# A change to a kernel

A Trainium2 kernel in raw Bass. Each change is traced through the code before it is run; then its result is given, and at the end why.

## The inputs

From the reference program:

~~~python
kernel_name = 'mk_hybrid_d1_jaxref_r8_55ced4'
~~~

The reference program's inputs, by name, type and shape:

~~~text
L0_attn_a_x: float32 [8, 256, 256]
L0_attn_a_nu_log: float32 [32]
L0_attn_a_theta_log: float32 [32]
L0_attn_a_B_re: float32 [32, 256]
L0_attn_a_B_im: float32 [32, 256]
L0_attn_a_C_re: float32 [256, 32]
L0_attn_a_C_im: float32 [256, 32]
L0_attn_a_D: float32 [256]
L0_attn_b_Wq: float32 [256, 256]
L0_attn_b_bq: float32 [256]
L0_attn_b_Wk: float32 [256, 256]
L0_attn_b_bk: float32 [256]
L0_attn_b_Wv: float32 [256, 256]
L0_attn_b_bv: float32 [256]
L0_attn_b_Wo: float32 [256, 256]
L0_attn_b_bo: float32 [256]
L0_ffn_W_up: float32 [1024, 256]
L0_ffn_W_gate: float32 [1024, 256]
L0_ffn_W_down: float32 [256, 1024]
~~~

## The kernel

This version passes the check below. Parts that the changes do not touch are left out, as marked.

~~~python
import concourse.bass as bass
from concourse import mybir
from contextlib import ExitStack
def hybrid_block_kernel(nc, x, nu, theta, b_maps, c_maps, dvec,
                        wq, bq, wk, bk, wv, bv, wo, bo, w_up, w_gate, w_down, out):
    F32, F16, BF16, I32 = mybir.dt.float32, mybir.dt.float16, mybir.dt.bfloat16, mybir.dt.int32
    ALU, ACT, AX = mybir.AluOpType, mybir.ActivationFunctionType, mybir.AxisListType
    P = 128
    B, T, D = x.shape
    TT = T // P
    KD = D // P
    FE = w_up.shape[1]
    NE = FE // P
    H = 16
# ... lines 15 to 17 left out
    HG = 4
    NG = H // HG
# ... lines 20 to 29 left out
    Q_PART = (0, 1, 2, 0, 0, 1)
    K_PART = (0, 1, 0, 1, 2, 0)
    NORM_SCALE = (1.0, UP, 1.0, UP)
    ctx = ExitStack()
    with ctx:
        def sb(name, shape, dt):
            return ctx.enter_context(nc.sbuf_tensor(name, shape, dt))
        def sem(name):
            return ctx.enter_context(nc.semaphore(name))
        wu_q = sb("wu_q", [P, KD, FE], F16)
        wg_q = sb("wg_q", [P, KD, FE], F16)
        wd_q = sb("wd_q", [P, NE, D], F16)
# ... lines 42 to 44 left out
        wo_s = sb("wo_s", [P, KD, D], F32)
# ... lines 46 to 70 left out
        k_down = sb("k_down", [P, 2], F32)
# ... lines 72 to 77 left out
        xin = sb("xin", [P, TT, D], F32)
        x1 = sb("x1", [P, TT, D], F32)
        x2 = sb("x2", [P, TT, D], F32)
        x2b = sb("x2b", [P, TT, D], F32)
        x3 = sb("x3", [P, TT, D], F32)
        x4 = sb("x4", [P, TT, D], F32)
        xd = sb("xd", [P, TT, D], F32)
        h = [sb(f"h{n}", [P, TT, D], F32) for n in range(4)]
        stats = sb("stats", [P, 4, TT, 6], F32)
        mv = sb("mv", [P, 4, TT, 2], F32)
        vs = sb("vs", [P, 4, TT], F32)
        rstd = sb("rstd", [P, 4, TT], F32)
        hT = {n: sb(f"h{n}T", [P, KD, T], F32) for n in (0, 2)}
        hT_hi = {n: sb(f"h{n}T_hi", [P, KD, T], F16) for n in (1, 3)}
        hT_lo = {n: sb(f"h{n}T_lo", [P, KD, T], F16) for n in (1, 3)}
        rec = sb("rec", [P, 4, T], F32)
# ... lines 94 to 96 left out
        hid = sb("hid", [P, 2, 2, T], F32)
        hid_hi = sb("hid_hi", [P, NE, T], F16)
        hid_lo = sb("hid_lo", [P, NE, T], F16)
# ... lines 100 to 104 left out
        v_s = sb("v_s", [P, TT, H, 2 * HD], F32)
        nmax = sb("nmax", [P, TT, H], F32)
        nmax_r = sb("nmax_r", [P, TT, H], F32)
        nmax_p = sb("nmax_p", [P, TT, 3, H], BF16)
# ... lines 109 to 111 left out
        rsum = sb("rsum", [P, TT, H], F32)
        o = sb("o", [P, TT, D], F32)
        oT = sb("oT", [P, KD, T], F32)
        absw = [absw0[:, :], pexp[:, :, :].rearrange("p a s -> p (a s)")[:, 0:KD * FE],
                q_even[:, :, :].rearrange("p h t -> p (h t)").bitcast(F32)]
        signs = [sign0[:, :], uT[:, :, :].rearrange("p a t -> p (a t)").bitcast(F16),
                 parts[:, :, :, :].rearrange("p a m t -> p (a m t)")[:, 0:KD * FE].bitcast(F16)]
        q_st, k_st = ([even, w_f[m][:, :].bitcast(BF16).rearrange("p (h t) -> p h t", h=H)]
                      for m, even in enumerate((q_even, k_even)))
        ffn_ps = [ctx.enter_context(nc.psum_tensor(f"ffn_ps{n}", [P, 2, T], F32)) for n in range(3)]
        att_ps = ctx.enter_context(nc.psum_tensor("att_ps", [P, 3, 512], F32))
# ... lines 123 to 128 stand in the diff
        s_wf = [sem(f"ffn_weight{m}_in") for m in range(3)]
        s_const = sem("constants_ready")
        s_abs = sem("weight_abs_sums")
        s_tot = sem("weight_totals")
        s_sgn = [sem(f"ffn_weight{m}_signs") for m in range(3)]
        s_quant = [sem(f"ffn_weight{m}_quantised") for m in range(3)]
# ... lines 135 to 150 left out
        s_st0 = [sem(f"stats{n}_ready") for n in range(4)]
        s_mv = [sem(f"moments{n}_ready") for n in range(4)]
# ... lines 153 to 156 left out
        s_hi = [sem(f"norm{n}T_copied") for n in range(4)]
# ... lines 158 to 165 left out
        s_ug = [sem(f"up_gate{f}_done") for f in range(2)]
        s_th = [sem(f"tanh{f}_done") for f in range(2)]
        s_up1 = [sem(f"gated_up{f}_ready") for f in range(2)]
        s_hid = [sem(f"hidden{f}_ready") for f in range(2)]
        s_hhi = [sem(f"hidden{f}_high_ready") for f in range(2)]
        s_hlo = [sem(f"hidden{f}_low_ready") for f in range(2)]
        s_dn = [sem(f"down{f}_done") for f in range(2)]
# ... lines 173 to 191 left out
        s_ut = sem("heads_turned")
        s_rs = sem("row_sums_inverted")
        s_on = sem("heads_normalised")
        s_ot = sem("attention_turned_back")
        s_oT = sem("attention_ready")
        s_xbo = sem("bias_added")
# ... lines 198 to 203 stand in the diff
            (bu_w[:, :, :, :], b_maps.rearrange("(k p) m n -> p k m n", p=P)),
            (c_w[:, :], c_maps),
            (d_b[:, :], dvec.partition_broadcast(P)),
        ]
        att_weights = [
            (bq_c[:, :], bq), (bk_c[:, :], bk),
# ... lines 210 to 213 left out
            (wo_s[:, :, :], wo.rearrange("(k p) o -> p k o", p=P)),
        ]
        def settled(eng):
            eng.nop(nofuse=True)
        block = ctx.enter_context(nc.Block())
        @block.sync
        def _(sp):
            x_v = x.rearrange("b (t p) d -> b p t d", p=P)
            o_v = out.rearrange("b (t p) d -> b p t d", p=P)
            sp.dma_start(nu_c[:, :], nu).then_inc(s_nu, 16)
            sp.dma_start(th_c[:, :], theta).then_inc(s_nu, 16)
            sp.dma_start(xin[:, :, :], x_v[0]).then_inc(s_x, 16)
            for dst, src in maps:
                sp.dma_start(dst, src).then_inc(s_maps, 16)
            for m, w in enumerate((w_up, w_gate, w_down)):
                sp.dma_start(w_f[m][:, :].rearrange("p (k e) -> p k e", e=w.shape[1]),
                             w.rearrange("(k p) e -> p k e", p=P)).then_inc(s_wf[m], 16)
            for dst, src in att_weights:
                sp.dma_start(dst, src).then_inc(s_w, 16)
            def load_x(q):
                sp.wait_ge(s_xd, q * TT)
                sp.wait_ge(s_h[0], q)
                sp.dma_start(xin[:, :, :], x_v[q]).then_inc(s_x, 16)
            def stack(odd, m, a):
                part = (Q_PART, K_PART)[m]
                for c in range(len(part)):
                    if part[c] == a:
                        rows = (q_st, k_st)[m][odd][c * HD:(c + 1) * HD].rearrange("i (g k) t -> i g (k t)", g=HT)
                        src = parts[:, a, m * KD:(m + 1) * KD, :].rearrange("p k t -> p (k t)")
                        sp.dma_start(rows, src).then_inc(s_st, 16)
            def first_stacks():
                sp.wait_ge(s_down_q, 2)
                for m in range(2):
                    for a in range(3):
                        sp.wait_ge(s_first, m * 4 + (1, 3, 4)[a])
                        stack(0, m, a)
            def stacks(q, odd):
                for a, ready in enumerate((s_p0, s_p1, s_p2)):
                    sp.wait_ge(ready, q)
                    for m in range(2):
                        stack(odd, m, a)
            def max_rows(q, odd):
                sp.wait_ge(s_ms, q + 1)
                for a in range(3):
                    sp.dma_start(q_st[odd][CR + a:CR + a + 1], nmax_t[a * H:(a + 1) * H]).then_inc(s_mr, 16)
            def store(q):
                sp.wait_ge(s_res[1], q + 1)
                sp.dma_start(o_v[q], x4[:, :, :]).then_inc(s_out, 16)
            def first_trip():
                load_x(2)
                sp.wait_ge(s_ones, 1)
                sp.wait_ge(s_quant[1], NE // 2)
                sp.dma_start(k_st[1][CR:CR + 3], k_even[CR:CR + 3]).then_inc(s_odd, 16)
# ... lines 267 to 271 left out
            def trip(b, odd, load=True):
                if load:
                    load_x(b + 3)
                max_rows(b, odd)
                sp.wait_ge(s_lt, b * N2)
                settled(sp)
                stacks(b + 1, 1 - odd)
                store(b - 1)
                sp.wait_ge(s_out, b * 16)
                settled(sp)
            def last_trip(b, odd):
                max_rows(b, odd)
                store(b - 1)
                sp.wait_ge(s_out, b * 16)
            load_x(1)
            first_trip()
            second_trip()
            with nc.sync.Fori(1, B - 4, 2) as b:
                trip(b, 1)
                trip(b + 1, 0)
# ... lines 292 to 299 stand in the diff
            n = [0]
            def link(ins):
                n[0] += 1
                ins.then_inc(s_pprep, 1)
                pool.wait_ge(s_pprep, n[0])
            g.iota(steps_i[:, :], pattern=[[1, T]], base=0, channel_multiplier=0)
# ... lines 306 to 311 left out
            def norm_rstd(n_, q):
                pool.wait_ge(s_mv[n_], q + 1)
                settled(pool)
                g.tensor_scalar(vs[:, n_], mv[:, n_, :, 1], LN_EPS, NORM_SCALE[n_] ** -2,
                                ALU.add, ALU.mult).then_inc(s_vs[n_], 1)
                pool.wait_ge(s_vs[n_], q + 1)
                g.tensor_tensor(rstd[:, n_], vs[:, n_], expo[:, 0:1].to_broadcast([P, TT]),
                                ALU.pow).then_inc(s_rstd[n_], 1)
            def skip(q, apart=False):
                pool.wait_ge(s_h[0], q + 1)
                for t in range(TT):
                    g.tensor_tensor(xd[:, t], h[0][:, t], d_b[:, :], ALU.mult).then_inc(s_dh, 1)
                if apart:
                    pool.wait_ge(s_rec, q * 2 + 2)
                for t in range(TT):
                    pool.wait_ge(s_dh, q * TT + t + 1)
                    g.tensor_tensor(xd[:, t], xd[:, t], xin[:, t], ALU.add).then_inc(s_xd, 1)
            def hidden_low(f, q, u):
                pool.wait_ge(s_hhi[f], q * (NE // 2) + u + 1)
                g.tensor_tensor(hid_lo[:, 2 * u:2 * u + 2], hid[:, u % 2], hid_hi[:, 2 * u:2 * u + 2],
                                ALU.subtract).then_inc(s_hlo[f], 1)
            def quantise_down(u):
# ... lines 334 to 336 left out
                mag, sgn_w = (t.rearrange("p (k e) -> p k e", e=D)[:, at] for t in (absw[2], signs[2]))
                g.tensor_scalar(mag, mag, whalf[:, 2:3], None, ALU.is_gt).then_inc(s_over, 1)
                pool.wait_ge(s_over, u - 1)
                g.tensor_tensor(wd_q[:, at], mag, sgn_w, ALU.mult).then_inc(s_down_q, 1)
            def add_bias(q, first):
# ... lines 342 to 344 left out
                for t in range(TT):
                    ins = g.tensor_tensor(x2b[:, t], x2[:, t], bo_b[:, :], ALU.add)
                ins.then_inc(s_xbo, 1)
            def mask(q, k):
                v = pexp[:, k % 2]
                for m, blocks in enumerate((v[:, 0:HG * T].rearrange("p (h q) -> p h q", h=HG)[:, :, 0:P],
                                            v[:, HG * T:SLOT].rearrange("p (h q) -> p h q", h=HG))):
                    pool.wait_ge(s_exp, q * N2 + 2 * k + m + 1)
                    settled(pool)
# ... lines 354 to 381 left out
            def second_trip():
                add_bias(0, first=True)
                for u in range(1, NE // 2):
# ... lines 385 to 395 left out
            def trip(b, rec=True, load=True):
# ... lines 397 to 402 left out
                if rec:
# ... lines 404 to 416 left out
                if rec:
# ... lines 418 to 429 left out
            first_trip()
            second_trip()
            with nc.gpsimd.Fori(1, B - 3) as b:
                trip(b)
            trip(B - 3, load=False)
# ... lines 435 to 449 stand in the diff
                    act.wait_ge(s_up1[f], q * (NE // 2) + u - 1)
                a.activation(th[:, u % 2], ffn_ps[2 * u % 3][:, :], ACT.Tanh,
                             scale=k_tanh[:, 0:1]).then_inc(s_th[f], 1)
            def high(f, q, u):
                act.wait_ge(s_hid[f], q * (NE // 2) + u + 1)
                a.copy(hid_hi[:, 2 * u:2 * u + 2], hid[:, u % 2]).then_inc(s_hhi[f], 1)
            def swiglu(f, q, us):
                for u in us:
                    tanh(f, q, u)
                    if u:
                        high(f, q, u - 1)
            def biased(q, m):
                act.wait_ge(s_qk, q * 2 + m + 1)
                for t in range(KD):
                    ins = a.activation(qk[:, m * KD + t], att_ps[:, m, t * T:(t + 1) * T], ACT.Identity,
                                       bias=(bq4, bk_c)[m][:, t:t + 1], scale=(HD ** -0.5, 1.0)[m])
                ins.then_inc(s_qkb, 1)
            def max_turned(q):
                act.wait_ge(s_mt, q + 1)
                a.copy(nmax_t[:, :], att_side[0:3 * H, 0:P].bitcast(BF16)).then_inc(s_ms, 1)
            def exp(q, k):
                if k >= 2:
                    act.wait_ge(s_pv, q * NG + k - 1)
                for m, (c0, c1, src) in enumerate((
                        (0, HG * T, att_ps[:, 0:2, :].rearrange("p a b -> p (a b)")),
                        (HG * T, SLOT, att_ps[:, 2, :]))):
                    act.wait_ge(s_lt, q * N2 + 2 * k + m + 1)
                    a.activation(pexp[:, k % 2, c0:c1], src, ACT.Exp).then_inc(s_exp, 1)
            def copy_heads(q, half):
                act.wait_ge(s_pv, q * NG + 2 * half + 2)
                a.copy(uT[:, half], att_side[:, :]).then_inc(s_uc, 1)
            def copy_oT(q):
                act.wait_ge(s_ot, q + 1)
                a.copy(oT[:, :, :], att_ps[:, 2, :].rearrange("p (k t) -> p k t", k=KD)).then_inc(s_oT, 1)
# ... lines 484 to 490 left out
            copy_hT(0, 0)
# ... lines 492 to 507 left out
            copy_hT(1, 0)
# ... lines 509 to 512 left out
            def first_trip():
# ... lines 514 to 529 left out
                copy_hT(1, 1)
                biased(0, 1)
                tanh(0, 1, 0)
                tanh(0, 1, 1)
                high(0, 1, 0)
            def second_trip():
                copy_hT(0, 2)
                swiglu(0, 1, (2, 3))
                high(0, 1, 3)
                copy_hT(2, 1)
                max_turned(0)
                biased(1, 0)
                copy_hT(1, 2)
                biased(1, 1)
                exp(0, 0)
                exp(0, 1)
                tanh(0, 2, 0)
                exp(0, 2)
                copy_heads(0, 0)
                exp(0, 3)
                tanh(0, 2, 1)
                copy_heads(0, 1)
                high(0, 2, 0)
                copy_oT(0)
            def trip(b, rec=True):
                if rec:
                    copy_hT(0, b + 2)
                tanh(0, b + 1, 2)
                high(0, b + 1, 1)
                tanh(0, b + 1, 3)
                copy_hT(3, b - 1)
                high(0, b + 1, 2)
                high(0, b + 1, 3)
                act.wait_ge(s_dn[0], b + 2)
                tanh(1, b - 1, 0)
                copy_hT(2, b + 1)
                tanh(1, b - 1, 1)
                max_turned(b)
                biased(b + 1, 0)
                high(1, b - 1, 0)
                biased(b + 1, 1)
                if rec:
                    copy_hT(1, b + 2)
                exp(b, 0)
                tanh(1, b - 1, 2)
                high(1, b - 1, 1)
                exp(b, 1)
                tanh(1, b - 1, 3)
                exp(b, 2)
                high(1, b - 1, 2)
                copy_heads(b, 0)
                exp(b, 3)
                high(1, b - 1, 3)
                if rec:
                    tanh(0, b + 2, 0)
                copy_heads(b, 1)
                copy_oT(b)
                if rec:
                    tanh(0, b + 2, 1)
                    act.wait_ge(s_dn[1], b)
                    high(0, b + 2, 0)
# ... lines 591 to 610 stand in the diff
            with nc.scalar.Fori(1, B - 2) as b:
# ... lines 612 to 618 stand in the diff
        def _(dve):
            v = nc.vector
            n = [0]
            def link(ins):
                n[0] += 1
                ins.then_inc(s_prep, 1)
                dve.wait_ge(s_prep, n[0])
            def moments(m, q, src):
                for t in range(TT):
                    ins = v.bn_stats(stats[:, m, t], src[:, t])
                ins.then_inc(s_st0[m], 1)
                dve.wait_ge(s_st0[m], q + 1)
                settled(dve)
                for t in range(TT):
                    ins = v.bn_aggr(mv[:, m, t], stats[:, m, t])
                ins.then_inc(s_mv[m], 1)
            def normalise(m, q, src):
                dve.wait_ge(s_rstd[m], q + 1)
                for t in range(TT):
# ... lines 638 to 646 stand in the diff
                v.scalar_tensor_tensor(rec[:, 0], att_side[:, 0:T], col[:, 5:6], cos_t[:, :], ALU.mult, ALU.mult)
                v.scalar_tensor_tensor(rec[:, 1], att_side[:, T:2 * T], col[:, 12:13], sin_t[:, :], ALU.mult,
                                       ALU.mult).then_inc(s_rot, 1)
                dve.wait_ge(s_rot, q * 2 + 1)
                v.tensor_tensor(rec[:, 2], rec[:, 0], rec[:, 1], ALU.add).then_inc(s_rot, 1)
                dve.wait_ge(s_rot, q * 2 + 2)
                v.tensor_tensor_scan(rec[:, 3], decay[:, :], rec[:, 2], 0.0, ALU.mult, ALU.add).then_inc(s_rec, 1)
                dve.wait_ge(s_rec, q * 2 + 1)
                v.tensor_tensor(rec_o[:, :], rec[:, 3], rot_out[:, :], ALU.mult).then_inc(s_rec, 1)
            def residual1(q):
                dve.wait_ge(s_xd, q * TT + TT)
                dve.wait_ge(s_y, q + 1)
                v.tensor_tensor(x1[:, :, :].rearrange("p t d -> p (t d)"), att_side[:, :],
                                xd[:, :, :].rearrange("p t d -> p (t d)"), ALU.add).then_inc(s_x1, 1)
                dve.wait_ge(s_x1, q + 1)
            def hidden(f, q, ks):
                for k in ks:
                    u = k // 2
                    if k % 2 == 0:
                        dve.wait_ge(s_th[f], q * (NE // 2) + u + 1)
                        if u >= 2:
                            dve.wait_ge(s_hlo[f], q * (NE // 2) + u - 1)
                        v.scalar_tensor_tensor(up1[:, u % 2], th[:, u % 2], 1.0, ffn_ps[k % 3][:, :],
                                               ALU.add, ALU.mult).then_inc(s_up1[f], 1)
                    else:
                        dve.wait_ge(s_ug[f], q * NE + k + 1)
                        dve.wait_ge(s_up1[f], q * (NE // 2) + u + 1)
                        v.scalar_tensor_tensor(hid[:, u % 2], up1[:, u % 2], KHID, ffn_ps[k % 3][:, :],
                                               ALU.mult, ALU.mult).then_inc(s_hid[f], 1)
            def ffn_residual(f, q, src, dst):
                dve.wait_ge(s_dn[f], q + 1)
                v.scalar_tensor_tensor(dst[:, :, :].rearrange("p t d -> p (t d)"), ffn_side[:, :], k_down[:, 1:2],
                                       src[:, :, :].rearrange("p t d -> p (t d)"),
                                       ALU.mult, ALU.add).then_inc(s_res[f], 1)
            def take_v(q):
                dve.wait_ge(s_v, q + 1)
                for t in range(TT):
                    ins = v.tensor_tensor(v_s[:, t, :, 0:HD],
                                          att_ps[:, 2, t * D:(t + 1) * D].rearrange("p (h d) -> p h d", h=H),
                                          bv_b[:, :].rearrange("p (h d) -> p h d", h=H), ALU.add)
                ins.then_inc(s_vr, 1)
            def first_parts(m):
# ... lines 689 to 692 left out
                v.tensor_tensor(qk_r[:, ts, :], qk[:, ts, :], parts[:, 0, ts], ALU.subtract).then_inc(s_first, 1)
# ... lines 694 to 696 left out
                v.tensor_tensor(parts[:, 2, ts], qk_r[:, ts, :], parts[:, 1, ts], ALU.subtract).then_inc(s_first, 1)
# ... lines 698 to 703 left out
            def rest1(q):
                dve.wait_ge(s_p0, q)
                v.tensor_tensor(qk_r[:, :, :], qk[:, :, :], parts[:, 0], ALU.subtract).then_inc(s_r1, 1)
            def part2(q):
                dve.wait_ge(s_p1, q)
                v.tensor_tensor(parts[:, 2], qk_r[:, :, :], parts[:, 1], ALU.subtract).then_inc(s_p2, 1)
            def row_max(q, g):
                hs = slice(g * HG, (g + 1) * HG)
                dve.wait_ge(s_s, q * N2 + 2 * g + 1)
                v.tensor_reduce(nmax[:, 1, hs], att_ps[:, 0:2, :].rearrange("p a (h k) -> p (a h) k", k=T), AX.X,
                                ALU.max, negate=True).then_inc(s_max, 1)
                dve.wait_ge(s_s, q * N2 + 2 * g + 2)
                v.tensor_reduce(nmax[:, 0, hs], att_ps[:, 2, :].rearrange("p (h k) -> p h k", k=P), AX.X,
                                ALU.max, negate=True).then_inc(s_max, 1)
            def max_parts(q):
# ... lines 719 to 721 left out
                v.tensor_tensor(nmax_r[:, :, :], nmax[:, :, :], nmax_p[:, :, 0], ALU.subtract).then_inc(s_mp, 1)
# ... lines 723 to 725 left out
                v.tensor_tensor(nmax_p[:, :, 2], nmax_r[:, :, :], nmax_p[:, :, 1], ALU.subtract).then_inc(s_mp, 1)
# ... lines 727 to 736 left out
            def residual3(q, dst):
                dve.wait_ge(s_wo, q + 1)
                dve.wait_ge(s_xbo, q + 1)
                v.tensor_tensor(dst[:, :, :].rearrange("p t d -> p (t d)"), att_side[:, :],
                                x2b[:, :, :].rearrange("p t d -> p (t d)"), ALU.add).then_inc(s_x3, 1)
                dve.wait_ge(s_x3, q + 1)
# ... lines 743 to 748 left out
            v.tensor_scalar(col[:, 2:3], col[:, 0:1], -1.0, -1.0, ALU.mult, ALU.add).then_inc(s_mag, 1)
# ... lines 750 to 754 left out
            v.tensor_scalar(col[:, 4:5], col[:, 11:12], 1.0, 0.0, ALU.add, ALU.max).then_inc(s_omg, 1)
# ... lines 756 to 766 left out
            v.tensor_tensor(turn[:, 0], turn[:, 1], turn[:, 2], ALU.subtract).then_inc(s_phase, 1)
# ... lines 768 to 770 left out
            v.tensor_tensor(turn[:, 1], turn[:, 1], turn[:, 2], ALU.subtract).then_inc(s_phase, 1)
# ... lines 772 to 782 left out
            def quantise(m, us):
                for u in us:
# ... lines 785 to 792 left out
                    v.scalar_tensor_tensor(out, mag, whalf[:, m:m + 1], sgn_w, ALU.is_gt,
                                           ALU.mult).then_inc(s_quant[m], 1)
            recurrence(0)
            threshold(0)
            v.tensor_scalar(k_tanh[:, :], wscale[:, 0:1], 0.5 / UP, None, ALU.mult).then_inc(s_tab, 1)
# ... lines 798 to 809 left out
            v.tensor_scalar(whalf[:, 2:3], wscale[:, 2:3], 0.5, None, ALU.mult).then_inc(s_half, 1)
# ... lines 811 to 840 left out
            def second_trip():
# ... lines 842 to 846 left out
                dve.wait_ge(s_xbo, 1)
# ... lines 848 to 863 left out
                hidden(0, 2, (0,))
                normalise(0, 3, xin)
                hidden(0, 2, (1, 2))
                dve.wait_ge(s_pv, NG)
# ... lines 868 to 870 left out
                hidden(0, 2, (3,))
                residual3(0, x3)
            def trip(b, rec=True, load=True):
                moments(3, b - 1, x3)
                row_max(b, 0)
                normalise(3, b - 1, x3)
                hidden(0, b + 1, (4,))
                row_max(b, 1)
                hidden(0, b + 1, (5,))
                low(3, b - 1)
                hidden(0, b + 1, (6, 7))
                row_max(b, 2)
                if rec:
                    recurrence(b + 2)
                dve.wait_ge(s_xbo, b + 1)
                ffn_residual(0, b + 1, x1, x2)
                dve.wait_ge(s_res[0], b + 2)
                moments(2, b + 1, x2)
                normalise(2, b + 1, x2)
                row_max(b, 3)
                max_parts(b)
                if rec:
                    residual1(b + 2)
                hidden(1, b - 1, (0,))
                if rec:
                    moments(1, b + 2, x1)
                hidden(1, b - 1, (1,))
                if rec:
                    normalise(1, b + 2, x1)
                hidden(1, b - 1, (2, 3))
                part0(b + 1)
                if rec:
                    low(1, b + 2)
                hidden(1, b - 1, (4,))
                rest1(b + 1)
                hidden(1, b - 1, (5,))
                part1(b + 1)
                if load:
                    dve.wait_ge(s_x, b * 16 + 64)
                    moments(0, b + 3, xin)
                hidden(1, b - 1, (6,))
                part2(b + 1)
                hidden(1, b - 1, (7,))
                if rec:
                    dve.wait_ge(s_hlo[1], b * (NE // 2) - 1)
                    hidden(0, b + 2, (0,))
                dve.wait_ge(s_pv, b * NG + NG)
                take_v(b + 1)
                normalise_heads(b, 0)
                normalise_heads(b, 1)
                if load:
                    normalise(0, b + 3, xin)
                if rec:
                    hidden(0, b + 2, (1,))
                    dve.wait_ge(s_hlo[1], b * (NE // 2))
# ... lines 926 to 949 stand in the diff
            second_trip()
            with nc.vector.Fori(1, B - 3) as b:
                trip(b)
# ... lines 953 to 970 stand in the diff
                pe.wait_ge(s_hi[0], q + 1)
                for m in range(2):
                    for c in range(KD):
                        ins = t_.matmul(att_side[:, m * T:(m + 1) * T], bu_w[:, c, m], hT[0][:, c],
                                        start=(c == 0), stop=(c == KD - 1))
                ins.then_inc(s_bu, 1)
            def output_map(q):
                pe.wait_ge(s_rec, q * 2 + 2)
                for t in range(TT):
                    ins = t_.matmul(att_side[:, t * D:(t + 1) * D], rec_o[:, t * P:(t + 1) * P], c_w[:, :],
                                    start=True, stop=True)
                ins.then_inc(s_y, 1)
            def up_gate(f, q, ks, fresh=False):
                m = 2 * f + 1
                if ks[0] == 0:
                    pe.wait_ge(s_hi[m], q + 1)
                    pe.wait_ge(s_lo[m], q + 1)
                for k in ks:
                    u, j = k // 2, k % 2
                    if fresh:
                        pe.wait_ge(s_quant[j], u + 1)
                    if k >= 3 and j:
                        pe.wait_ge(s_up1[f], q * (NE // 2) + u)
                    elif k >= 3:
                        pe.wait_ge(s_hid[f], q * (NE // 2) + u - 1)
                    for e in (2 * u, 2 * u + 1):
                        for c in range(KD):
                            for part, src in enumerate((hT_hi[m], hT_lo[m])):
                                ins = t_.matmul(ffn_ps[k % 3][:, e % 2], (wu_q, wg_q)[j][:, c, e * P:(e + 1) * P],
                                                src[:, c], start=(c == 0 and part == 0),
                                                stop=(c == KD - 1 and part == 1))
                    ins.then_inc(s_ug[f], 1)
            def down(f, q, t, fresh=False):
                for e in range(NE):
                    if fresh and e < NE // 2:
                        pe.wait_ge(s_quant[2], e // 2 + 1)
                    elif fresh:
                        pe.wait_ge(s_down_q, e // 2 - 1)
                    if t == 0 and e in (0, NE - 2):
                        pe.wait_ge(s_hlo[f], q * (NE // 2) + NE // 2 - (e == 0))
                    for part, src in enumerate((hid_hi, hid_lo)):
                        ins = t_.matmul(ffn_side[:, t * D:(t + 1) * D], src[:, e, t * P:(t + 1) * P], wd_q[:, e],
                                        start=(e == 0 and part == 0), stop=(e == NE - 1 and part == 1))
                if t == TT - 1:
                    ins.then_inc(s_dn[f], 1)
            def project(q, m):
                pe.wait_ge(s_hi[2], q + 1)
                for t in range(KD):
                    for c in range(KD):
                        ins = t_.matmul(att_ps[:, m, t * T:(t + 1) * T], (wq_s, wk_s)[m][:, c, t * P:(t + 1) * P],
                                        hT[2][:, c], start=(c == 0), stop=(c == KD - 1))
                ins.then_inc(s_qk, 1)
            def project_v(q):
                for t in range(TT):
                    for c in range(KD):
                        ins = t_.matmul(att_ps[:, 2, t * D:(t + 1) * D], hT[2][:, c, t * P:(t + 1) * P],
                                        wv_s[:, c], start=(c == 0), stop=(c == KD - 1))
                ins.then_inc(s_v, 1)
            def scores(q, g, odd):
                if g == 0:
                    pe.wait_ge(s_st, q * ST + ST)
                    pe.wait_ge(s_vr, q + 1)
                else:
                    pe.wait_ge(s_max, q * N2 + 2 * g - 1)
                m2 = causal[:, :].unsqueeze(1).to_broadcast([P, 2, P])
                for j in range(HG // 2):
                    t_.matmul(att_ps[:, j, :].rearrange("p (h k) -> p h k", h=2)[:, :, P:T], ident_b[:, :], m2,
                              start=True, stop=False, skip_group_check=True)
                    for hh in range(2):
                        hd = g * HG + 2 * j + hh
                        ins = t_.matmul(att_ps[:, j, hh * T:(hh + 1) * T], q_st[odd][0:CR, hd, P:T], k_st[odd][0:CR, hd],
                                        start=False, stop=(hh == 1), skip_group_check=True)
                ins.then_inc(s_s, 1)
                if g:
                    pe.wait_ge(s_max, q * N2 + 2 * g)
                m4 = causal[:, :].unsqueeze(1).to_broadcast([P, HG, P])
                t_.matmul(att_ps[:, 2, :].rearrange("p (h k) -> p h k", h=HG), ident_b[:, :], m4,
                          start=True, stop=False, skip_group_check=True)
                for hh in range(HG):
                    hd = g * HG + hh
                    ins = t_.matmul(att_ps[:, 2, hh * P:(hh + 1) * P], q_st[odd][0:CR, hd, 0:P],
                                    k_st[odd][0:CR, hd, 0:P],
                                    start=False, stop=(hh == HG - 1), skip_group_check=True)
                ins.then_inc(s_s, 1)
# ... lines 1055 to 1061 left out
            def logits_t(q, g, odd):
                if g == 0:
                    pe.wait_ge(s_mr, q * 48 + 48)
                    pe.wait_ge(s_max, q * N2 + N2)
                else:
                    pe.wait_ge(s_exp, q * N2 + 2 * g - 1)
                for hh in range(HG):
                    hd = g * HG + hh
                    ins = t_.matmul(att_ps[:, hh // 2, (hh % 2) * T:(hh % 2 + 1) * T], k_st[odd][0:CR + 3, hd, 0:P],
                                    q_st[odd][0:CR + 3, hd], start=True, stop=True)
                ins.then_inc(s_lt, 1)
                if g:
                    pe.wait_ge(s_exp, q * N2 + 2 * g)
                for hh in range(HG):
                    hd = g * HG + hh
                    ins = t_.matmul(att_ps[:, 2, hh * P:(hh + 1) * P], k_st[odd][0:CR + 3, hd, P:T],
                                    q_st[odd][0:CR + 3, hd, P:T], start=True, stop=True)
                ins.then_inc(s_lt, 1)
            def weigh_v(q, g):
                pe.wait_ge(s_msk, q * N2 + 2 * g + 1)
                if g == 2:
                    pe.wait_ge(s_uc, q * 2 + 1)
                c0 = (g % 2) * T
                for hh in range(HG):
                    t_.matmul(att_side[32 * hh:32 * hh + 32, c0:c0 + T], v_s[:, 0, g * HG + hh],
                              pexp[:, g % 2, hh * T:(hh + 1) * T], start=True, stop=False, skip_group_check=True)
                pe.wait_ge(s_msk, q * N2 + 2 * g + 2)
                for hh in range(HG):
                    ins = t_.matmul(att_side[32 * hh:32 * hh + 32, c0 + P:c0 + T], v_s[:, 1, g * HG + hh],
                                    pexp[:, g % 2, HG * T + hh * P:HG * T + (hh + 1) * P],
                                    start=False, stop=True, skip_group_check=True)
                ins.then_inc(s_pv, 1)
# ... lines 1094 to 1109 left out
            def project_out(q):
                pe.wait_ge(s_oT, q + 1)
                for t in range(TT):
                    for c in range(KD):
                        ins = t_.matmul(att_side[:, t * D:(t + 1) * D], oT[:, c, t * P:(t + 1) * P], wo_s[:, c],
                                        start=(c == 0), stop=(c == KD - 1))
                ins.then_inc(s_wo, 1)
# ... lines 1117 to 1121 left out
            def total(m):
                pe.wait_ge(s_abs, m + 1)
                t_.matmul(att_ps[:, m, 0:1], ones[:, :], wsum[:, m:m + 1], start=True, stop=True).then_inc(s_tot, 1)
# ... lines 1125 to 1146 left out
            def second_trip():
# ... lines 1148 to 1180 left out
                up_gate(0, 2, (3,))
                pe.wait_ge(s_vr, 2)
                turn_back(0)
                project_out(0)
            def trip(b, odd, rec=True):
                pe.wait_ge(s_x3, b)
                if rec:
                    transpose_norm(0, b + 2)
                scores(b, 0, odd)
                up_gate(0, b + 1, (4, 5))
                scores(b, 1, odd)
                up_gate(0, b + 1, (6,))
                transpose_norm(3, b - 1)
                up_gate(0, b + 1, (7,))
                if rec:
                    input_maps(b + 2)
                scores(b, 2, odd)
                pe.wait_ge(s_hi[3], b)
                pe.wait_ge(s_lo[3], b)
                down(0, b + 1, 0)
                down(0, b + 1, 1)
                up_gate(1, b - 1, (0,))
                scores(b, 3, odd)
                up_gate(1, b - 1, (1, 2))
                transpose_norm(2, b + 1)
                if rec:
# ... lines 1207 to 1209 left out
                if rec:
# ... lines 1211 to 1213 left out
                up_gate(1, b - 1, (3, 4))
                if rec:
                    pe.wait_ge(s_hi[2], b + 2)
                    transpose_norm(1, b + 2)
                pe.wait_ge(s_qkb, b * 2 + 4)
                logits_t(b, 0, odd)
                up_gate(1, b - 1, (5,))
                logits_t(b, 1, odd)
                up_gate(1, b - 1, (6,))
                weigh_v(b, 0)
                logits_t(b, 2, odd)
                up_gate(1, b - 1, (7,))
                weigh_v(b, 1)
                logits_t(b, 3, odd)
                if rec:
                    pe.wait_ge(s_up1[1], b * (NE // 2))
                    up_gate(0, b + 2, (0,))
                weigh_v(b, 2)
                weigh_v(b, 3)
# ... lines 1233 to 1236 left out
                if rec:
                    pe.wait_ge(s_hid[1], b * (NE // 2))
                    up_gate(0, b + 2, (1,))
                down(1, b - 1, 0)
                pe.wait_ge(s_vr, b + 2)
                turn_back(b)
# ... lines 1243 to 1272 stand in the diff
            pe.wait_ge(s_ones, 1)
            second_trip()
            pe.wait_ge(s_odd, 16)
            with nc.tensor.Fori(1, B - 4, 2) as b:
                trip(b, 1)
                trip(b + 1, 0)
# ... lines 1279 to 1289 stand in the diff
    from concourse.bass_utils import run_bass_kernel_spmd
    a = {k.replace("L0_attn_a_", "a_").replace("L0_attn_b_", "b_").replace("L0_ffn_", "f_"): np.asarray(v)
         for k, v in inputs.items()}
    heads = lambda w: w.reshape(8, 2, 16, 256).transpose(3, 1, 2, 0).reshape(256, 256)
    bias = lambda b: b.reshape(8, 2, 16).transpose(2, 0, 1).reshape(128, 2)
    b_re, b_im, c_re, c_im = (a[k].T for k in ("a_B_re", "a_B_im", "a_C_re", "a_C_im"))
# ... lines 1296 to 1315 left out
~~~

## The check

Each version is built for the chip and then run in the instruction-level simulator with its race detector on. The run must end, and the outputs must be finite and agree with the reference within bounds. A version can fail by a data race, a semaphore race, a deadlock, NaN or inf, wrong values, a read of memory that it has not written, or a refusal by the build. The simulator fills memory that was never written with NaN and refuses most reads of bytes that still belong to an earlier tile. The race detector takes semaphore waits and drains, with what follows from them, as order. Queue order serves between TensorE's matmuls and transposes, except in the row-tile case below; on another engine it does not order a compute instruction's write after an earlier compute instruction's read, whatever the distance. It also counts as data races, when nothing orders them, two engines on one PSUM bank and 32-partition quadrant, reads included; two matmuls from different row tiles of one tiling mode into one bank and quadrant; and two Pool instructions in which different Q7 cores both read or both write the same 16 partitions, the cores being counted from each operand's start partition. A wait on an engine's compute instruction covers its earlier compute instructions. Most reads of SBUF or PSUM bytes last written under another tensor's name are refused, padding included.

## Change 1, to the kernel above

~~~diff
--- before.py
+++ after.py
@@ -123,6 +123,8 @@
         att_side = ctx.enter_context(nc.psum_tensor("att_side", [P, 512], F32))
         ffn_side = ctx.enter_context(nc.psum_tensor("ffn_side", [P, 512], F32))
         side = [att_side, ffn_side, ffn_side, ffn_side]
+        last_wo = (att_side[:, 0:D], att_ps[:, 1, 0:D])
+        last_down = (ffn_side[:, 0:D], att_ps[:, 0, 0:D])
         s_nu = sem("nu_theta_in")
         s_maps = sem("recurrence_maps_in")
         s_w = sem("attention_weights_in")
@@ -198,6 +200,11 @@
         s_wo = sem("wo_done")
         s_x3 = sem("x3_ready")
         s_out = sem("out_written")
+        s_wo_half = sem("last_wo_halves_done")
+        s_last = sem("last_norm_steps")
+        s_last_lo = sem("last_hidden_low_ready")
+        s_dn_half = sem("last_down_halves_done")
+        s_res_half = sem("last_residual_halves_ready")
         N2 = 2 * NG
         ST = 16 * (len(Q_PART) + len(K_PART))
         maps = [
@@ -292,8 +299,10 @@
             trip(B - 3, 1, load=False)
             trip(B - 2, 0, load=False)
             last_trip(B - 1, 1)
-            store(B - 1)
-            sp.wait_ge(s_out, B * 16)
+            for t in range(TT):
+                sp.wait_ge(s_res_half, t + 1)
+                sp.dma_start(o_v[B - 1][:, t], x4[:, t]).then_inc(s_out, 16)
+            sp.wait_ge(s_out, (B + 1) * 16)
         @block.gpsimd
         def _(pool):
             g = nc.gpsimd
@@ -435,15 +444,16 @@
             trip(B - 2, load=False, rec=False)
             last_trip(B - 1)
             norm_rstd(3, B - 1)
-            for u in range(NE // 2):
+            for u in range(NE // 2 - 1):
                 hidden_low(1, B - 1, u)
         @block.scalar
         def _(act):
             a = nc.scalar
-            def copy_hT(n, q):
+            def copy_hT(n, q, src=None):
                 act.wait_ge(s_tr[n], q + 1)
                 dst = hT[n] if n in hT else hT_hi[n]
-                a.copy(dst[:, :, :], side[n][:, :].rearrange("p (k t) -> p k t", k=KD)).then_inc(s_hi[n], 1)
+                src = side[n] if src is None else src
+                a.copy(dst[:, :, :], src[:, :].rearrange("p (k t) -> p k t", k=KD)).then_inc(s_hi[n], 1)
             def tanh(f, q, u):
                 act.wait_ge(s_ug[f], q * NE + 2 * u + 1)
                 if u >= 2:
@@ -591,20 +601,20 @@
             def last_trip(b):
                 copy_hT(3, b - 1)
                 tanh(1, b - 1, 0)
+                max_turned(b)
                 tanh(1, b - 1, 1)
-                max_turned(b)
                 high(1, b - 1, 0)
+                exp(b, 0)
+                tanh(1, b - 1, 2)
+                exp(b, 1)
                 high(1, b - 1, 1)
-                tanh(1, b - 1, 2)
-                tanh(1, b - 1, 3)
-                exp(b, 0)
-                high(1, b - 1, 2)
-                exp(b, 1)
                 exp(b, 2)
                 copy_heads(b, 0)
+                tanh(1, b - 1, 3)
                 exp(b, 3)
+                high(1, b - 1, 2)
+                copy_heads(b, 1)
                 high(1, b - 1, 3)
-                copy_heads(b, 1)
                 copy_oT(b)
             first_trip()
             second_trip()
@@ -612,7 +622,7 @@
                 trip(b)
             trip(B - 2, rec=False)
             last_trip(B - 1)
-            copy_hT(3, B - 1)
+            copy_hT(3, B - 1, att_side)
             swiglu(1, B - 1, range(NE // 2))
             high(1, B - 1, NE // 2 - 1)
         @block.vector
@@ -638,9 +648,10 @@
                     ins = v.tensor_scalar(h[m][:, t], src[:, t], mv[:, m, t, 0:1], rstd[:, m, t:t + 1],
                                           ALU.subtract, ALU.mult)
                 ins.then_inc(s_h[m], 1)
-            def low(m, q):
+            def low(m, q, src=None):
                 dve.wait_ge(s_hi[m], q + 1)
-                v.tensor_tensor(hT_lo[m][:, :, :], side[m][:, :].rearrange("p (k t) -> p k t", k=KD),
+                src = side[m] if src is None else src
+                v.tensor_tensor(hT_lo[m][:, :, :], src[:, :].rearrange("p (k t) -> p k t", k=KD),
                                 hT_hi[m][:, :, :], ALU.subtract).then_inc(s_lo[m], 1)
             def recurrence(q):
                 dve.wait_ge(s_bu, q + 1)
@@ -926,24 +937,33 @@
                     hidden(0, b + 2, (2,))
                 ffn_residual(1, b - 1, x3, x4)
                 dve.wait_ge(s_res[1], b)
+                if not rec:
+                    row_max(b + 1, 0)
                 residual3(b, x3)
                 if rec:
                     hidden(0, b + 2, (3,))
             def last_trip(b):
                 moments(3, b - 1, x3)
-                row_max(b, 0)
+                row_max(b, 1)
                 normalise(3, b - 1, x3)
-                row_max(b, 1)
+                row_max(b, 2)
                 low(3, b - 1)
-                row_max(b, 2)
-                hidden(1, b - 1, (0,))
                 row_max(b, 3)
                 max_parts(b)
-                hidden(1, b - 1, range(1, NE))
+                hidden(1, b - 1, range(NE))
                 normalise_heads(b, 0)
                 normalise_heads(b, 1)
-                residual3(b, x1)
-                moments(3, b, x1)
+                dve.wait_ge(s_xbo, b + 1)
+                for t in range(TT):
+                    dve.wait_ge(s_wo_half, t + 1)
+                    v.tensor_tensor(x1[:, t], last_wo[t], x2b[:, t], ALU.add).then_inc(s_last, 1)
+                    dve.wait_ge(s_last, 2 * t + 1)
+                    v.bn_stats(stats[:, 3, t], x1[:, t]).then_inc(s_last, 1)
+                dve.wait_ge(s_last, 2 * TT)
+                settled(dve)
+                for t in range(TT):
+                    ins = v.bn_aggr(mv[:, 3, t], stats[:, 3, t])
+                ins.then_inc(s_mv[3], 1)
                 normalise(3, b, x1)
                 ffn_residual(1, b - 1, x3, x4)
             first_trip()
@@ -953,18 +973,24 @@
             trip(B - 3, load=False)
             trip(B - 2, load=False, rec=False)
             last_trip(B - 1)
-            low(3, B - 1)
+            low(3, B - 1, att_side)
             hidden(1, B - 1, range(NE))
+            dve.wait_ge(s_hhi[1], B * (NE // 2))
+            v.tensor_tensor(hid_lo[:, NE - 2:NE], hid[:, 1], hid_hi[:, NE - 2:NE], ALU.subtract).then_inc(s_last_lo, 1)
             dve.wait_ge(s_out, (B - 1) * 16)
-            ffn_residual(1, B - 1, x1, x4)
+            for t, src in enumerate(last_down):
+                dve.wait_ge(s_dn_half, t + 1)
+                v.scalar_tensor_tensor(x4[:, t], src, k_down[:, 1:2], x1[:, t], ALU.mult,
+                                       ALU.add).then_inc(s_res_half, 1)
         @block.tensor
         def _(pe):
             t_ = nc.tensor
-            def transpose_norm(m, q):
+            def transpose_norm(m, q, out=None):
                 pe.wait_ge(s_h[m], q + 1)
+                out = side[m] if out is None else out
                 for t in range(TT):
                     for c in range(KD):
-                        ins = t_.transpose(side[m][:, c * T + t * P:c * T + (t + 1) * P],
+                        ins = t_.transpose(out[:, c * T + t * P:c * T + (t + 1) * P],
                                            h[m][:, t, c * P:(c + 1) * P], ident[:, :])
                 ins.then_inc(s_tr[m], 1)
             def input_maps(q):
@@ -1243,30 +1269,41 @@
                 if rec:
                     up_gate(0, b + 2, (2,))
                 down(1, b - 1, 1)
+                if not rec:
+                    pe.wait_ge(s_oT, b + 1)
+                    scores(b + 1, 0, 1 - odd)
                 project_out(b)
                 if rec:
                     up_gate(0, b + 2, (3,))
             def last_trip(b, odd):
+                scores(b, 1, odd)
+                scores(b, 2, odd)
+                transpose_norm(3, b - 1)
+                scores(b, 3, odd)
+                up_gate(1, b - 1, (0, 1, 2))
                 pe.wait_ge(s_x3, b)
-                scores(b, 0, odd)
-                scores(b, 1, odd)
-                transpose_norm(3, b - 1)
-                scores(b, 2, odd)
-                up_gate(1, b - 1, (0, 1))
-                scores(b, 3, odd)
-                up_gate(1, b - 1, (2, 3))
                 turn_max(b)
-                up_gate(1, b - 1, (4, 5, 6, 7))
+                up_gate(1, b - 1, (3, 4))
                 logits_t(b, 0, odd)
                 logits_t(b, 1, odd)
-                for g in range(NG):
-                    weigh_v(b, g)
-                    if g + 2 < NG:
-                        logits_t(b, g + 2, odd)
+                up_gate(1, b - 1, (5,))
+                weigh_v(b, 0)
+                logits_t(b, 2, odd)
+                weigh_v(b, 1)
+                up_gate(1, b - 1, (6,))
+                logits_t(b, 3, odd)
+                weigh_v(b, 2)
+                up_gate(1, b - 1, (7,))
+                weigh_v(b, 3)
                 turn_heads(b, 0)
                 turn_heads(b, 1)
                 turn_back(b)
-                project_out(b)
+                pe.wait_ge(s_oT, b + 1)
+                for t in range(TT):
+                    for c in range(KD):
+                        ins = t_.matmul(last_wo[t], oT[:, c, t * P:(t + 1) * P], wo_s[:, c],
+                                        start=(c == 0), stop=(c == KD - 1))
+                    ins.then_inc(s_wo_half, 1)
                 down(1, b - 1, 0)
                 down(1, b - 1, 1)
             first_trip()
@@ -1279,11 +1316,21 @@
             trip(B - 3, 1)
             trip(B - 2, 0, rec=False)
             last_trip(B - 1, 1)
+            pe.wait_ge(s_last, 2 * TT)
+            transpose_norm(3, B - 1, att_side)
+            up_gate(1, B - 1, range(NE))
             pe.wait_ge(s_res[1], B - 1)
-            transpose_norm(3, B - 1)
-            up_gate(1, B - 1, range(NE))
-            down(1, B - 1, 0)
-            down(1, B - 1, 1)
+            pe.wait_ge(s_hlo[1], B * (NE // 2) - 1)
+            for e0, e1 in ((0, NE - 2), (NE - 2, NE)):
+                if e1 == NE:
+                    pe.wait_ge(s_last_lo, 1)
+                for t, dst in enumerate(last_down):
+                    for e in range(e0, e1):
+                        for part, src in enumerate((hid_hi, hid_lo)):
+                            ins = t_.matmul(dst, src[:, e, t * P:(t + 1) * P], wd_q[:, e],
+                                            start=(e == 0 and part == 0), stop=(e == NE - 1 and part == 1))
+                    if e1 == NE:
+                        ins.then_inc(s_dn_half, 1)
 def kernel(**inputs):
     import numpy as np
     import concourse.bacc as bacc
~~~

### Trace

1. The hunks in order.
 - Names `last_wo` (att_side bank, `att_ps` bank 1) and `last_down` (ffn_side bank, `att_ps` bank 0); no allocation.
 - Five semaphores.
 - SP: the final store becomes two half stores; the end wait is `(B + 1) * 16`.
 - Pool: the final `hidden_low` loop is one shorter.
 - ACT: `copy_hT` takes a source; `last_trip` is reordered; the last copy reads `att_side`.
 - DVE: `low` takes a source; `row_max(b + 1, 0)` joins the trip with `rec=False`; `last_trip` is rewritten; the tail has its own low part and half residuals.
 - PE: `transpose_norm` takes an output; `scores(b + 1, 0)` moves into trip B-2; `last_trip` and the tail are rewritten.

2. Sizes: the code implies T = D = 256, TT = KD = 2, NE = 8, NG = 4, N2 = 8. PSUM holds ffn_ps (3 banks), att_ps (3), att_side and ffn_side: eight banks. Each half is 256 fp32, half of one bank, and the four halves lie in four different banks.

3. Early scores. Trip B-2 has odd = 0, so `scores(b + 1, 0, 1 - odd)` uses slot 1, as `last_trip(B - 1, 1)` does. It waits `s_st` at B*ST; SP issues `stacks(b + 1, ...)` in its trip B-2 after part0/1/2 of B-1, all earlier on DVE. Are the three att_ps banks free? `pe.wait_ge(s_oT, b + 1)` is met by ACT's copy_oT(B-2), which covers every earlier exp on ACT, and `s_vr` at B covers DVE up to take_v(B-1), row_max(b, 3) included. If normalise_heads reads att_ps, that follows take_v on DVE; turn_back, whose lines are left out, needs its output `o` before s_ot, so s_oT comes after it.

4. Can DVE stall? In trip B-2 it runs `row_max(b + 1, 0)` before `residual3(b, x3)`. PE issues scores before project_out, and scores needs only s_oT, s_st and s_vr. The order matches on both engines. nmax group 0 is overwritten after max_parts(B-2) read it; the row_max wait on s_s passes through scores, which waited on the later take_v, so that write after read is ordered by semaphore and not by queue.

5. PE last_trip, b = B-1, q = B-2. scores(b,1) waits s_max 8b+1 and 8b+2, given by the moved row_max. scores(b,2) needs 8b+3 and 8b+4 from row_max(b,1), which DVE runs before normalise. transpose_norm(3) then needs s_h[3] = B-1, from the normalise between row_max 1 and 2. It writes ffn_side, last read by ffn_residual(1, B-3), earlier on DVE than that s_h. scores(b,3) needs row_max(b,2), which precedes low. No cycle.

6. What did the early `pe.wait_ge(s_x3, b)` guard? residual3(B-2) reads att_side. Before the wait's new place PE writes att_ps, ffn_side and ffn_ps only. The lines of turn_max are left out, but max_turned shows that its result is in att_side, and the wait stands directly before it.

7. The up_gate steps against ACT and DVE. k=0..2 run before turn_max, so ACT's tanh 0 and then max_turned are fed; tanh 1 needs k=2, already issued. k=3 needs s_up1 4q+1 (hidden 0, after tanh 0). k=4 needs hidden 1. logits_t(b,1) needs exp(b,0), which follows high 0 (hidden 1). tanh 2 needs k=4, issued before logits. k=5 needs hidden 2. exp(b,2) needs weigh_v(0) and logits 2. copy_heads 0 needs weigh_v(1). tanh 3 needs k=6, issued after weigh_v(1); logits 3 needs exp 2, ahead of tanh 3. k=7 needs hidden 4, which needs tanh 2 and s_hlo 4q+1 from high 0. All close on PE, ACT and DVE.

8. Pool in last_trip is left out. high 2 now follows exp 3, and high 3 follows copy_heads(b,1), which needs weigh_v(3). A Pool order with hidden_low 2 before mask 1, or hidden_low 3 before mask 3, would be a cycle. The printed lines do not show it; it remains the open risk.

9. Last out projection. PE waits s_oT = B, which covers both copy_heads reads of att_side on ACT; banks 0 and 1 of att_ps are behind turn_back's input as in step 3. t=0 fills att_side and increments; t=1 fills att_ps bank 1. DVE reads att_side while PE writes another bank, so no collision. `s_xbo` at B guards x2b. x1 was last read by ffn_residual(0, B-1), closed by the trip's s_res[0] wait.

10. s_last: add 0 →1, bn_stats 0 →2, add 1 →3, bn_stats 1 →4. The waits are 1, 3, 4, and each needs every increment issued so far, so nothing else can meet them. bn_aggr follows the wait for 4. The old readers of mv and stats (norm_rstd, normalise and bn_aggr of B-2) are behind s_hi[3], which low waited on.

11. Dropped increments: residual3(B-1) and project_out(B-1) no longer raise s_x3 and s_wo to B; no printed line waits for those. s_dn[1] ends at B-1, and ffn_residual(1, B-2) waits for exactly B-1. s_res[1] ends at B-1: store(B-2) and PE's tail wait want B-1.

12. The tail transposes write att_side. PE waits s_last ≥ 4, so both DVE adds are done, and s_h[3] = B. ACT copies att_side, DVE's low waits s_hi[3]; nothing writes att_side again. The parameter `out` supports the same slicing as `side[m]`. hT_hi[3] is overwritten after s_tr, later on PE than up_gate(1, B-2).

13. Low part of u=3. Pool gives u = 0..2, so s_hlo[1] ends at 4(B-1)+3 = 4B-1, which PE awaits. hidden with u=3 wants 4q+2, met. DVE waits s_hhi[1] ≥ 4B, the final `high`, then writes `hid_lo[:, 6:8]` from `hid[:, 1]`: 3 % 2 = 1, the right half. Earlier readers of hid_lo in down(1, B-2) precede up_gate(1, B-1) on PE, and hidden waited on that s_ug. All operands are SBUF from partition 0, legal on DVE.

14. The last down. s_res[1] ≥ B-1 frees ffn_side from ffn_residual(1, B-2). e=0..5 goes into ffn_side, then into att_ps bank 0, both groups left open, then e=6,7 finishes each. Does one start clear the other's bits? The Trainium skill's PSUM page limits a `first_mm` clear to the output's own bank and quadrants, and these banks differ. start occurs only at e=0 part 0, stop only at e=7 part 1. hid_hi 6:8 is covered through s_last_lo, behind s_hhi.

15. Half residuals. s_dn_half 1 lets DVE read ffn_side while PE writes att_ps bank 0. Each instruction has one PSUM tensor. x4 is overwritten after s_out ≥ (B-1)*16; the next DMAs on s_out start only after s_res_half, so no other increment can meet that wait. Total: (B-1) + 2 stores = B+1, matching SP's final wait for the full count.

16. Weighing: every printed wait closes. The riskiest new access is the early score write over att_ps; `pe.wait_ge(s_oT, b + 1)` with s_vr closes it. Pool's unseen order in last_trip leaves a modest chance of deadlock. The forecast is a pass.

Verdict before the run: it passes the check (chance of passing: 80 in 100).

### Result

The version passed the check. It also gave the right result on a Trainium2 chip.

## Why change 1 passed

A near version failed with a semaphore race:

~~~text
SemaphoreRace: DVE (I-2152) increments semaphore 179:hidden1_low_ready from 31 to 32 and is not ordered after PE (I-4808)'s wait for it >= 31, which can be met by Pool (I-732) (incremented it to 31) and also by this update: on hardware the wait may pass after either.
~~~

From that version to this one:

~~~diff
--- before.py
+++ after.py
@@ -203,4 +203,5 @@
         s_wo_half = sem("last_wo_halves_done")
         s_last = sem("last_norm_steps")
+        s_last_lo = sem("last_hidden_low_ready")
         s_dn_half = sem("last_down_halves_done")
         s_res_half = sem("last_residual_halves_ready")
@@ -976,5 +977,5 @@
             hidden(1, B - 1, range(NE))
             dve.wait_ge(s_hhi[1], B * (NE // 2))
-            v.tensor_tensor(hid_lo[:, NE - 2:NE], hid[:, 1], hid_hi[:, NE - 2:NE], ALU.subtract).then_inc(s_hlo[1], 1)
+            v.tensor_tensor(hid_lo[:, NE - 2:NE], hid[:, 1], hid_hi[:, NE - 2:NE], ALU.subtract).then_inc(s_last_lo, 1)
             dve.wait_ge(s_out, (B - 1) * 16)
             for t, src in enumerate(last_down):
@@ -1320,6 +1321,8 @@
             up_gate(1, B - 1, range(NE))
             pe.wait_ge(s_res[1], B - 1)
+            pe.wait_ge(s_hlo[1], B * (NE // 2) - 1)
             for e0, e1 in ((0, NE - 2), (NE - 2, NE)):
-                pe.wait_ge(s_hlo[1], (B - 1) * (NE // 2) + e1 // 2)
+                if e1 == NE:
+                    pe.wait_ge(s_last_lo, 1)
                 for t, dst in enumerate(last_down):
                     for e in range(e0, e1):
~~~

The easiest place to break is the low part of the last hidden pair, which moves from Pool to DVE. Pool's loop now stops at `range(NE // 2 - 1)`, so Pool raises `s_hlo[1]` to B*4 - 1 at most; the message's 31 fits that with B = 8. PE's tail waits for exactly that value before the first down matmuls, and DVE's subtract over `hid_lo[:, NE - 2:NE]` signals `s_last_lo` instead, which PE awaits only when `e1 == NE`.

In the near version the DVE subtract raised `s_hlo[1]` itself, from 31 to 32. PE's first-part wait, (B - 1)*4 + 3 = 31, could then be met by Pool's increment or by DVE's, and nothing ordered DVE's increment after that wait or after Pool's increment to 31. Passing on DVE's increment would not show that Pool's part was done. The deciding rule is behind the message: a wait must not be open to a further increment that is ordered neither after the wait nor after the increments that it counted. With `then_inc(s_last_lo, 1)`, only Pool raises `s_hlo[1]`, and `s_last_lo` has a single increment and a single wait.

The early scores into `att_ps` are held by `pe.wait_ge(s_oT, b + 1)` together with the `s_vr` wait inside `scores`.

The trace in hindsight. The forecast was right. Step 13 decided it: it counts Pool's increments to 4B-1 and matches them to PE's wait, and step 14 covers the last pair through `s_last_lo`. It did not ask what a shared semaphore would do, which is the near version's fault.

Step 3 says the new wait on `s_oT` "is met by ACT's copy_oT(B-2)", which raises it to B-1 = b + 1: correct. Step 9's "PE waits s_oT = B" is also right, since there b = B-1.

Step 8 left Pool's hidden order in `last_trip` open as a possible deadlock; the run settles that it does not occur. Steps 3 and 6 partly rested on left-out lines of turn_back, normalise_heads and turn_max.

To carry over. When the last piece of a counted sequence moves to another engine, check whether any wait on the old counter could be met by the new engine's increment as well, with that increment ordered neither after the wait nor after the increments that it counted; a semaphore of its own for the moved piece closes that here.
